# A change to a kernel

A Trainium2 kernel in raw Bass. Each change is traced through the code before it is run; then its result is given, and at the end why.

## The inputs

From the reference program:

~~~python
kernel_name = 'mk_gnn_preln_d4_gnn_r32_b6d6f2'
~~~

The reference program's inputs, by name, type and shape:

~~~text
x: float32 [3125, 128]
src: int32 [53125]
dst: int32 [53125]
edge_weight: float32 [53125]
L0_gnn_W: float32 [128, 256]
L0_gnn_b: float32 [128]
L1_gnn_W1: float32 [257, 128]
L1_gnn_b1: float32 [128]
L1_gnn_W2: float32 [128, 128]
L1_gnn_b2: float32 [128]
L1_gnn_U1: float32 [256, 128]
L1_gnn_c1: float32 [128]
L1_gnn_U2: float32 [128, 128]
L1_gnn_c2: float32 [128]
L2_gnn_W_emb: float32 [128, 128]
L2_gnn_b_emb: float32 [128]
L2_gnn_W1: float32 [128, 256]
L2_gnn_att_src1: float32 [2, 128]
L2_gnn_att_dst1: float32 [2, 128]
L2_gnn_b1: float32 [256]
L2_gnn_W2: float32 [256, 128]
L2_gnn_att_src2: float32 [1, 128]
L2_gnn_att_dst2: float32 [1, 128]
L2_gnn_b2: float32 [128]
L3_gnn_Wl1: float32 [128, 128]
L3_gnn_bl1: float32 [128]
L3_gnn_Wr1: float32 [128, 128]
L3_gnn_Wl2: float32 [128, 128]
L3_gnn_bl2: float32 [128]
L3_gnn_Wr2: float32 [128, 128]
~~~

## The kernel

This version passes the check below. Parts that the changes do not touch are left out, as marked.

~~~python
from contextlib import ExitStack
import numpy as np
import concourse.bass as bass
from concourse import mybir
N, D, E = 3125, 128, 53125
P = 125
W = N // P
EDGES = 128
TILES = -(-E // EDGES)
STEPS = TILES + W - 1
SK, SJ = 110, 4
Q = 20
QW = -(-N // Q)
NP = QW * Q
CSTEPS = TILES + QW - 1
CK, CJ = 52, 11
GCN_ROUNDS, GCN_STEPS, CNT_PER_ROUND = 44, 10, 13
TABLES = 5
GE = TABLES * EDGES
MSG_ROUNDS, MSG_SLOTS, HALF = 55, 8, 4
SUM_BANKS = (1, 2, 3, 6)
GROUP = 5
GROUPS = W // GROUP
GC = GROUP * P
KEEP = 12
BIG = 3.0e38
SLOPE = 0.2
# ... lines 28 to 30 left out
ALU = mybir.AluOpType
ACT = mybir.ActivationFunctionType
AX = mybir.AxisListType
RMAX = bass.bass_isa.ReduceOp.max
STAGES = (("steps", SJ), ("counts", CJ),
# ... lines 36 to 43 left out
def before(stage):
    n = 0
    for name, rounds in STAGES:
        if name == stage:
            return n
        n += rounds
    raise KeyError(stage)
def after(stage):
    return before(stage) + dict(STAGES)[stage]
def gnn(nc, a, out):
    ctx = ExitStack()
    with ctx:
        def sb(name, shape, dt=f32):
            return ctx.enter_context(nc.sbuf_tensor(name, shape, dt))
        sems = {}
        def sig(name):
            if name not in sems:
                sems[name] = ctx.enter_context(nc.semaphore(name))
            return sems[name]
        def dram(name, shape, dt=f32):
            return nc.dram_tensor(name, shape, dt).ap()
# ... lines 65 to 72 left out
        rows_d = [dram(f"rows{n}_d", [2, N]) for n in range(3)]
        agg_d = [dram(f"agg{n}_d", [N, D]) for n in range(2)]
        k_d = dram("k_d", [P, (W - KEEP) * NP], f16)
        def nodes(ap):
            return ap.rearrange("(w p) d -> p w d", p=P)
        K = sb("K", [128, W, NP], f16)
        U = sb("U", [128, 11100])
# ... lines 80 to 84 left out
        bias = sb("bias", [128, 9, D])
# ... lines 86 to 91 left out
        KA = K[:, KEEP:, :].rearrange("p b d -> p (b d)").bitcast(f32)
        def carve(arena, words):
            at = [0]
            def take(*shape, dt=f32):
                size = int(np.prod(shape))
                need = size if dt in (f32, i32) else -(-size // 2)
                assert at[0] + need <= words, (at[0], need, words)
                v = arena[:, at[0]:at[0] + need]
                at[0] += need
                if dt is not f32:
                    v = v.bitcast(dt)[:, 0:size]
                if len(shape) == 2:
                    v = v.rearrange("p (a b) -> p a b", a=shape[0])
                elif len(shape) == 3:
                    v = v.rearrange("p (a b c) -> p a b c", a=shape[0], b=shape[1])
                return v
            return take
        UWORDS, KWORDS = 11100, (W - KEEP) * NP // 2
        take = carve(U, UWORDS)
        SRC = take(STEPS, dt=i32)
        LAST = take(STEPS)
        IK, CIK = take(STEPS, dt=i32), take(CSTEPS, dt=i32)
        SRCF = take(STEPS)
        WT = take(STEPS)
        KEY, SLO = take(CSTEPS, dt=f16), take(CSTEPS, dt=f16)
        HN = take(W, D)
# ... lines 118 to 122 left out
        take = carve(U, UWORDS)
        take(3 * STEPS + CSTEPS)
        macc = take(W, D + 1)
        MG = take(MSG_SLOTS, D)
        lasthot = take(MSG_SLOTS, P)
        Qc = take(MSG_SLOTS, D)
        take = carve(wts[:, :, :].rearrange("p a b -> p (a b)"), 8 * D)
# ... lines 130 to 132 left out
        take = carve(rowv_all, 4 * W)
        take(2 * W)
        again, spare = take(TABLES), take(1)
        take = carve(KA, KWORDS)
        X, H, Y, T, HT, QU = (take(W * D) for _ in range(6))
        w3 = lambda v: v.rearrange("p (w d) -> p w d", w=W)
        mrhs = [Y[:, n * 512:(n + 1) * 512] for n in range(2)]
        dlb = [Y[:, (2 + n) * 512:(3 + n) * 512] for n in range(2)]
        penb = [Y[:, (4 + n) * 512:(5 + n) * 512] for n in range(2)]
        relu, scan = T[:, 0:512], T[:, 512:1024]
        back = T[:, 1024:1024 + HALF * (D + 1)].rearrange("p (s c) -> p s c", s=HALF)
        take = carve(KA, KWORDS)
        st_i = take(SJ, 4 * EDGES, dt=i32)
        st_w = take(SJ, EDGES)
        st_f = [take(SJ, EDGES) for _ in range(4)]
        ct_i = take(CJ, 2 * EDGES, dt=i32)
        ct_f = [take(CJ, EDGES) for _ in range(5)]
        ct_q = take(CJ, EDGES, dt=i32)
        tl_i = take(TILES, dt=i32)
        tl_f = [take(TILES) for _ in range(5)]
        tl_q = take(TILES, dt=i32)
        stp = take(SJ, 6)
        ctp = take(CJ, 6)
        stp_i, ctp_i = take(2, SJ, dt=i32), take(2, CJ, dt=i32)
        take = carve(U, UWORDS)
        xw = take(W, D + 1)
        cols = take(12, W)
        AB = take(2, GC)
        zs = take(5, GC)
        r2 = take(3, GC)
        yg = take(GROUP, D)
        att = take(2, D)
        take = carve(U, UWORDS)
        take(W * (D + 1) + 12 * W + 2 * GC)
        ATT_T = take(W * D)
        macc_att = ATT_T[:, 0:N]
        take = carve(U, UWORDS)
        V1, V2, V3 = take(W * (D + 1)), take(W * D), take(N)
        hs1 = U[:, 0:W * (3 * D + 2) // 2].bitcast(bf16).rearrange("p (w c) -> p w c", w=W)
        hs2 = U[:, UWORDS - W * (3 * D + 2) // 2:UWORDS].bitcast(bf16).rearrange("p (w c) -> p w c", w=W)
        S1, S2 = U[:, 0:W * D], U[:, W * D:2 * W * D]
        S3 = U[:, 2 * W * D:2 * W * D + N]
        H3 = U[:, UWORDS - W * D:UWORDS]
        sg0 = U[:, 5000:5000 + GROUP * D].rearrange("p (w d) -> p w d", w=GROUP)
        sg1 = U[:, 0:GROUP * D].rearrange("p (w d) -> p w d", w=GROUP)
        PS = ctx.enter_context(nc.psum_tensor("PS", [128, 8, 512], f32))
        mm = PS[:, 0:2, :].rearrange("p b (j c) -> p (b j) c", c=128)
        KB = K[:, 0:KEEP, :].rearrange("p b d -> p (b d)").bitcast(f32)
        take = carve(KB, KEEP * NP // 2)
        X0, T0 = (take(W * D) for _ in range(2))
        H0 = HN[:, :, :].rearrange("p w d -> p (w d)")
        gathered = [sig(f"gathered{n}") for n in range(MSG_SLOTS)]
        tabled = [sig(f"tabled{n}") for n in range(TABLES)]
        block = ctx.enter_context(nc.Block())
        def wide(v):
            return v[0:P, 0:W * D].rearrange("p (w d) -> p w d", w=W)
        def over_features(v):
            return v.unsqueeze(2).to_broadcast([P, W, D])
        def over_windows(v):
            return v.unsqueeze(1).to_broadcast([P, W, D])
        @block.sync
        def _(sp):
            def loads(name, *pairs):
                for dst, src in pairs:
                    sp.dma_start(dst, src).then_inc(sig(name), 16)
# ... lines 198 to 203 left out
            for t in range(TABLES):
                for w0 in range(0, W, 9):
                    w1 = min(w0 + 9, W)
                    loads("tables_zero", (sum_d[t][w0 * P:w1 * P].rearrange("(w p) d -> p w d", p=P), bias[0:P, 0:w1 - w0]))
            sp.wait_ge(sig("windows_made"), 2)
            loads("windows_out", (win_d.rearrange("(p j) -> p j", p=SK), stp_i[0:SK, 1, :]),
                  (cwin_d.rearrange("(p j) -> p j", p=CK), ctp_i[0:CK, 1, :]))
            sp.wait_ge(sig("windows_out"), 32)
            loads("windows_in", (IK[0:1], win_d.unsqueeze(0)), (CIK[0:1], cwin_d.unsqueeze(0)))
            sp.wait_ge(sig("h_made"), 1)
            loads("h0_out", (nodes(h0_d), wide(H0)))
# ... lines 215 to 219 left out
            def edge_rows(q, half):
                part = lambda v: v[bass.ds(q * TABLES, TABLES), :].rearrange("s e -> (s e)")
                sp.dma_start(dst_hot[half][0:P], part(dl_d).partition_broadcast(P)).then_inc(sig(f"edges_in{half}"), 16)
                sp.dma_start(src_row[half], part(src_d).partition_broadcast(128)).then_inc(sig(f"edges_in{half}"), 16)
# ... lines 224 to 226 left out
            with sp.Fori(1, GCN_ROUNDS) as r:
                for half in range(2):
                    sp.wait_ge(sig("summed"), r * GCN_STEPS + half * TABLES)
                    sp.sem_inc(sig("half_seen"), 1)
                    sp.wait_ge(sig("index_ready"), r * 2 + half)
                    edge_rows(r * 2 + half, half)
            sp.wait_ge(sig("cnt_added"), CSTEPS + 2)
# ... lines 234 to 251 left out
            loads("qrow_in", (QU[P:P + 1].rearrange("p (w d) -> p w d", w=W),
                              a["L1_wrow"].unsqueeze(1).to_broadcast([1, W, D])))
            sp.wait_ge(sig("dense_copied"), after("msg_P"))
            loads("p_out", (nodes(p_d), wide(Y)))
            def message_rows(q, half):
                part = lambda v: v[bass.ds(q * HALF, HALF), :].rearrange("s e -> (s e)")
                sem = sig(f"rows_in{half}")
                sp.dma_start(dlb[half][0:P], part(dl_d).partition_broadcast(P)).then_inc(sem, 16)
                sp.dma_start(penb[half], part(pen_d).partition_broadcast(128)).then_inc(sem, 16)
                sp.dma_start(mrhs[half][P:P + 1], part(w_d).unsqueeze(0)).then_inc(sem, 16)
            sp.wait_ge(sig("p_out"), 16)
            for half in range(2):
                message_rows(half, half)
            with sp.Fori(1, MSG_ROUNDS) as r:
                for half in range(2):
                    sp.wait_ge(sig("scan_ready"), r * 2 + half)
# ... lines 268 to 275 left out
                loads("xw_out", (nodes(xw_d[n]), wide((Y, H)[n])))
            sp.wait_ge(sig("x_out"), 16)
            sp.wait_ge(sig("xw_out"), 32)
            loads("k_in", (K[0:P, KEEP:, :].rearrange("p b d -> p (b d)"), k_d))
            loads("wts3_in", *[(wts[:, 5 + n, :], a[b]) for n, b in enumerate(("L3_Wl1", "L3_Wr1", "L3_Wl2"))])
            def store_out(sp, u, g):
                sp.wait_ge(sig("outs_free"), u * GROUPS + g + 1)
                loads("o_out", (o_d[u][g * GC:(g + 1) * GC, :].rearrange("(w p) d -> p w d", p=P), yg[0:P]))
            for u in range(3):
                if u < 2:
                    if u:
                        sp.wait_ge(sig("outs_ready"), GROUPS * u)
                    loads("xw_in", (xw[0:P, :, 0:D], nodes(xw_d[u])))
                    if u:
                        sp.wait_ge(sig("outs_free"), GROUPS * u)
                else:
                    sp.wait_ge(sig("outs_free"), GROUPS * u)
                loads("att_in", *[(att[0:P, n, :], a[b].partition_broadcast(P))
                                  for n, b in enumerate((f"L2_src{u}", f"L2_dst{u}"))])
                sp.wait_ge(sig("dense_copied"), after(f"rows{u}"))
                loads("rowsAB_out", (rows_d[u].rearrange("a (w p) -> (a w) p", p=P),
                                     yg[0:2 * W].rearrange("p a b -> p (a b)")[:, 0:P]))
                sp.wait_ge(sig("rowsAB_out"), 16 * (u + 1))
                for g in range(GROUPS):
                    if g:
                        sp.wait_ge(sig("exp_ready"), (u * GROUPS + g) * W)
                    loads("ab_in", (AB[0:P], rows_d[u][:, g * GC:(g + 1) * GC].unsqueeze(0).to_broadcast([P, 2, GC])))
                    if g:
                        store_out(sp, u, g - 1)
                store_out(sp, u, GROUPS - 1)
                if u == 1:
                    sp.wait_ge(sig("o_out"), 16 * 2 * GROUPS)
                    loads("o_in", (wide(V1), nodes(o_d[0])))
                    sp.wait_ge(sig("dense_copied"), after("gat_o0T"))
                    loads("o_in", (wide(V1), nodes(o_d[1])))
            sp.wait_ge(sig("dense_copied"), after("gat_x2"))
            loads("wts4_in", (wts[:, 0, :], a["L3_Wr2"]))
            sp.wait_ge(sig("o_out"), 16 * 3 * GROUPS)
            loads("x3_in", (wide(S1), nodes(x_d)), (wide(H3), nodes(o_d[2])))
            sp.wait_ge(sig("x3_made"), 1)
            loads("x3_out", (nodes(x_d), wide(S1)))
            sp.wait_ge(sig("h_made"), 4)
            loads("h3_out", (nodes(h3_d), wide(H3)))
            for v in range(2):
                for g in range(GROUPS):
                    sp.wait_ge(sig("sg_ready"), GROUP * (v * GROUPS + g + 2))
                    loads("agg_out", (agg_d[v][g * GC:(g + 1) * GC, :].rearrange("(w p) d -> p w d", p=P),
                                      (sg0, sg1)[v][0:P]))
                sp.wait_ge(sig("agg_out"), 16 * GROUPS * (v + 1) + 1)
                loads("s_in", (wide(S1), nodes(agg_d[v])))
                sp.wait_ge(sig("dense_copied"), after(f"sage{v + 1}_aT"))
                loads("s_in", (wide(S1), nodes((h3_d, g3_d)[v])))
                if v == 0:
                    sp.wait_ge(sig("g3_made"), 1)
                    loads("g3_out", (nodes(g3_d), wide(S1)))
            sp.wait_ge(sig("dense_copied"), after("sage2_out"))
            loads("x4_in", (wide(S2), nodes(x_d)))
            sp.wait_ge(sig("x4_made"), 1)
            loads("stored", (nodes(out), wide(S1)))
            sp.wait_ge(sig("stored"), 16)
        @block.gpsimd
        def _(pool):
            for name, free in (("msg_used", MSG_SLOTS), ("sums_added", HALF),
                               ("csum_ready", 2), ("cnt_copied", 2), ("cnt_added", 2), ("z_used", GROUP), ("sg_ready", GROUP),
                               ("picked_ready", 2), ("picked_copied", 2), ("summed", TABLES), ("rows_ready", 2), ("agg_out", 1),
                               ("relu_done", 1), ("msg_ready", 1), ("scan_ready", 1), ("back_ready", 1),
                               ("back_copied", 1), ("carried", 1), ("index_ready", 1), ("sums_ready", 1)):
                pool.sem_inc(sig(name), free)
            pool.wait_ge(sig("bias_zero"), 1)
            for t in range(TABLES):
                for half in range(2):
                    rows_ = slice(half * EDGES // 2, (half + 1) * EDGES // 2)
                    pool.dma_start(sum_d[t][N:][rows_], bias[rows_, 0, :]).then_inc(tabled[t], 16)
            def gather(dst, rows, index, sem):
                pool.indirect_dma_start(dst, None, rows, bass.IndirectOffsetOnAxis(ap=index, axis=0)).then_inc(sem, 16)
            pool.wait_ge(sig("windows_made"), 2)
            for j in range(SJ):
                gather(st_i[0:SK, j, :], a["edges"], stp_i[0:SK, 0, j:j + 1], sig("tiles_in"))
                gather(st_w[0:SK, j, :], a["weights"], stp_i[0:SK, 0, j:j + 1], sig("tiles_in"))
            for j in range(CJ):
                gather(ct_i[0:CK, j, :], a["ends"], ctp_i[0:CK, 0, j:j + 1], sig("ctiles_in"))
            pool.wait_ge(sig("h0_out"), 16)
            pool.memset(KB, 0.0).then_inc(sig("k_zero"), 1)
            pool.wait_ge(sig("tables_zero"), 16 * 3 * TABLES)
            with pool.Fori(0, GCN_ROUNDS) as r:
                for half in range(2):
                    for t in range(TABLES):
                        k = r * GCN_STEPS + (half * TABLES + t)
                        pool.wait_ge(sig("rows_ready"), k + 3)
                        pool.wait_ge(tabled[t], r * 32 + 16 * (half + 2))
                        pool.wait_ge(sig("index_ready"), r * 2 + (half + 2))
                        pool.sem_inc(sig("row_seen"), 1)
                        pool.indirect_dma_start(sum_d[t], bass.IndirectOffsetOnAxis(ap=index[:, half * TABLES + t:half * TABLES + (t + 1)], axis=0),
                                                rows[:, t, :], None, compute_op=ALU.add).then_inc(tabled[t], 16)
            pool.wait_ge(sig("p_out"), 16)
            with pool.Fori(0, MSG_ROUNDS) as r:
                for n in range(MSG_SLOTS):
                    k = r * MSG_SLOTS + n
                    pool.wait_ge(sig("msg_used"), k + 1)
                    pool.tensor_copy(index[:, n:n + 1], SRC[:, bass.ds(k, 1)]).then_inc(sig("index_copied"), 1)
                    pool.wait_ge(sig("index_copied"), k + 1)
                    pool.sem_inc(sig("index_seen"), 1)
# ... lines 378 to 382 left out
        def _(act):
            def copy_round(n, pairs, func=ACT.Copy, **kw):
                act.wait_ge(sig("dense_ready"), n + 1)
                for i, (dst, src) in enumerate(pairs):
                    ins = nc.scalar.activation(dst, src, func, **kw)
                ins.then_inc(sig("dense_copied"), 1)
            def turned(stage, dst):
                for g in range(GROUPS):
                    copy_round(before(stage) + g,
                               [(dst[:, g * GC:(g + 1) * GC].rearrange("p (w n) -> p w n", w=GROUP), mm[:, 0:GROUP, 0:P])])
            def straight(stage, dst):
                for g in range(GROUPS):
                    copy_round(before(stage) + g, [(dst[0:P, g * GROUP:(g + 1) * GROUP, 0:D], mm[0:P, 0:GROUP, :])])
            def roots(n):
                act.wait_ge(sig("root_in"), n)
                nc.scalar.activation(rowv[:, 1, :], rowv[:, 1, :], ACT.Sqrt).then_inc(sig("root_out"), 1)
            roots(1)
# ... lines 400 to 403 left out
            with act.Fori(0, GCN_ROUNDS) as r:
                def picked_copy(s):
                    k = r * GCN_STEPS + s
                    act.wait_ge(sig("picked_ready"), k + 3)
                    act.wait_ge(sig("summed"), k + (TABLES - 1))
                    nc.scalar.activation(picked[:, s % 2, :], PS[:, 2 + s % 2, 0:D], ACT.Copy)\
                        .then_inc(sig("picked_copied"), 1)
                def row_copy(s):
                    k = r * GCN_STEPS + s
                    act.wait_ge(sig("summed"), k + (TABLES + 1))
                    act.wait_ge(tabled[s % TABLES], r * 32 + 16 * (s // TABLES + 2))
                    nc.scalar.activation(rows[:, s % TABLES, :], PS[:, 6 + s % 2, 0:D], ACT.Copy)\
                        .then_inc(sig("rows_ready"), 1)
                for j in range(CNT_PER_ROUND):
# ... lines 418 to 421 left out
                    m = r * CNT_PER_ROUND + j
                    act.wait_ge(sig("csum_ready"), m + 3)
                    act.wait_ge(sig("cnt_added"), m + (1 if j else 2))
                    nc.scalar.activation(cnt[0:P, j % 2, :], PS[0:P, 4 + j % 2, 0:W * Q], ACT.Copy)\
                        .then_inc(sig("cnt_copied"), 1)
# ... lines 427 to 433 left out
            straight("msg_Q", wide(QU))
            act.wait_ge(sig("qrow_in"), 16)
            act.wait_ge(sig("windows_in"), 32)
            act.wait_ge(sig("macc_zero"), 1)
            def windows_act(r):
                return nc.values_load_multi_w_load_instructions(
                    IK[0:1, bass.ds(r * MSG_SLOTS, MSG_SLOTS)], engines=[mybir.EngineType.Activation], min_val=0, max_val=W - 1,
                    skip_runtime_bounds_check_because="steps' windows lie in this range by their construction")[1]
            def projections(window, half):
                for s in range(HALF):
                    n = half * HALF + s
                    nc.scalar.activation(Qc[0:P + 1, n, :], QU[0:P + 1].rearrange("p (w d) -> p w d", w=W)
                                         [:, bass.ds(window[n], 1), :].rearrange("p a d -> p (a d)"), ACT.Copy)\
                        .then_inc(sig("q_copied"), 1)
            def relu_half(r, half):
                act.wait_ge(sig("pre_ready"), r * 2 + (half + 1))
                act.wait_ge(sig("msg_ready"), r * 2 + (half + 1))
                nc.scalar.activation(relu, PS[:, 4, :], ACT.Relu, bias=bcol[:, 0:1]).then_inc(sig("relu_done"), 1)
            def copy_back(r, half):
                act.wait_ge(sig("back_ready"), r * 2 + (half + 2))
                act.wait_ge(sig("sums_ready"), r * MSG_SLOTS + (half * HALF + 1))
                nc.scalar.activation(back[:, :, 0:D], PS[:, 0, :].rearrange("p (s d) -> p s d", s=HALF), ACT.Copy)\
                    .then_inc(sig("back_copied"), 1)
            window = windows_act(0)
            projections(window, 0)
            projections(window, 1)
            relu_half(0, 0)
            with act.Fori(0, MSG_ROUNDS - 1) as r:
                window = windows_act(r + 1)
                for half, after_ in ((0, (r, 1)), (1, (r + 1, 0))):
                    projections(window, half)
                    relu_half(*after_)
                    copy_back(r, half)
            relu_half(MSG_ROUNDS - 1, 1)
            copy_back(MSG_ROUNDS - 1, 0)
            copy_back(MSG_ROUNDS - 1, 1)
            turned("msg_aT", T)
            for g in range(GROUPS):
                copy_round(before("msg_u") + g,
                           [(QU[:, g * GC:(g + 1) * GC].rearrange("p (w n) -> p w n", w=GROUP), mm[:, 0:GROUP, 0:P])],
                           ACT.Relu, bias=bcol[:, 1:2])
            straight("msg_out", wide(Y))
            roots(4)
            turned("gat_hT", HT)
            straight("gat_emb", wide(Y))
            turned("gat_eT", T)
            straight("gat_x0", wide(Y))
            straight("gat_x1", wide(H))
            for u in range(3):
                copy_round(before(f"rows{u}"), [(yg[0:2 * W].rearrange("p a b -> p (a b)")[:, 0:P], mm[0:2 * W, 0, 0:P])])
                for g in range(GROUPS):
                    act.wait_ge(sig("ab_in"), 16 * (u * GROUPS + g + 1))
                    with act.Fori(0, GROUPS) as q:
                        for c in range(GROUP):
                            n = q * GROUP + (u * W * GROUPS + g * W + c)
                            b = q * GROUP + c
                            act.wait_ge(sig("z_used"), n + 1)
                            if c >= 3:
                                act.wait_ge(sig("min_ready"), n - 2)
                            nc.scalar.activation(zs[0:P, c, :], AB[0:P, 0, :], ACT.Relu, scale=-1.0,
                                                 bias=cols[0:P, 9, bass.ds(b, 1)])
                            nc.scalar.activation(r2[0:P, c % 3, :], AB[0:P, 1, :], ACT.Relu, scale=-1.0,
                                                 bias=cols[0:P, 10, bass.ds(b, 1)]).then_inc(sig("pair_ready"), 1)
                        for c in range(GROUP):
                            n = q * GROUP + (u * W * GROUPS + g * W + c)
                            act.wait_ge(sig("min_ready"), n + 1)
                            nc.scalar.activation(zs[0:P, c, :], zs[0:P, c, :], ACT.Exp, scale=-1.0).then_inc(sig("exp_ready"), 1)
                if u == 1:
                    for n, dst in enumerate((V3, V2)):
                        act.wait_ge(sig("elu_in"), n + 1)
                        nc.scalar.activation(V2[0:P], V2[0:P], ACT.Exp).then_inc(sig("elu_out"), 1)
                        turned(f"gat_o{n}T", dst)
                    straight("gat_x2", xw)
            roots(5)
            for v in range(2):
                with act.Fori(0, GROUPS) as g:
                    for w in range(GROUP):
                        i = g * GROUP + (v * W + w)
                        act.wait_ge(sig("sage_ready"), i + 1)
                        if w == 0:
                            act.wait_ge(sig("agg_out"), g * 16 + (v * GROUPS * 16 + 1))
                        nc.scalar.activation((sg0, sg1)[v][0:P, w, :], PS[0:P, 3 + w, 2 * D:3 * D], ACT.Copy)\
                            .then_inc(sig("third_copied"), 1)
                turned(f"sage{v + 1}_aT", S2)
                turned(f"sage{v + 1}_hT", S3)
                straight(f"sage{v + 1}_out", wide(S1))
        @block.vector
        def _(dve):
            v_ = nc.vector
            step = sig("dve_step")
            done = [0]
            def link(ins):
                done[0] += 1
                ins.then_inc(step, 1)
                dve.wait_ge(step, done[0])
            def root(n, out):
                dve.wait_ge(sig("root_out"), n)
                if out is not None:
                    link(v_.tensor_scalar_max(rowv[:, 1, :], rowv[:, 1, :], out))
                link(v_.reciprocal(rowv[:, 1, :], rowv[:, 1, :]))
            def normalise(x, h, t, n):
                link(v_.tensor_reduce(rowv[:, 0, :], x, AX.X, ALU.add))
                link(v_.tensor_scalar_mul(rowv[:, 0, :], rowv[:, 0, :], 1.0 / D))
                link(v_.tensor_tensor(h, x, over_features(rowv[:, 0, :]), ALU.subtract))
                link(v_.tensor_tensor(t, h, h, ALU.mult))
                link(v_.tensor_reduce(rowv[:, 1, :], t, AX.X, ALU.add))
                v_.tensor_scalar(rowv[:, 1, :], rowv[:, 1, :], 1.0 / D, 1e-5, ALU.mult, ALU.add)\
                    .then_inc(sig("root_in"), 1)
                root(n, None)
                link(v_.tensor_tensor(h, h, over_features(rowv[:, 1, :]), ALU.mult))
                v_.tensor_scalar_max(h, h, 0.0).then_inc(sig("h_made"), 1)
            v_.memset(bias[:, :, :], 0.0).then_inc(sig("bias_zero"), 1)
            dve.wait_ge(sig("x_in"), 16)
            normalise(wide(X0), wide(H0), wide(T0), 1)
            def quotient(q, v, by, r, qi):
                link(v_.tensor_scalar_mul(qi, v, 1.0 / by))
                link(v_.tensor_copy(q, qi))
                link(v_.scalar_tensor_tensor(r, q, -float(by), v, ALU.mult, ALU.add))
                link(v_.scalar_tensor_tensor(q, r, 0.0, q, ALU.is_ge, ALU.add))
                link(v_.scalar_tensor_tensor(q, r, float(by), q, ALU.is_ge, ALU.add))
                link(v_.tensor_scalar_add(q, q, -1.0))
# ... lines 555 to 578 left out
            link(v_.tensor_tensor(f[2], part(st_i, 1), part(st_i, 2), ALU.is_equal))
            v_.tensor_scalar(f[2], f[2], -1.0, BIG, ALU.add, ALU.mult).then_inc(sig("step_rows"), 1)
            dve.wait_ge(sig("ctiles_in"), 16 * CJ)
            f = [v[0:CK] for v in ct_f]
# ... lines 583 to 598 left out
            dve.wait_ge(sig("windows_in"), 32)
            def windows_of(row, at, n, last):
                return nc.values_load_multi_w_load_instructions(
                    row[0:1, bass.ds(at, n)], engines=[mybir.EngineType.DVE], min_val=0, max_val=last,
                    skip_runtime_bounds_check_because="steps' windows lie in this range by their construction")[1]
            with dve.Fori(0, GCN_ROUNDS) as r:
                dve.wait_ge(sig("tables_zero"), 16 * 3 * TABLES)
                cwindow = windows_of(CIK, r * CNT_PER_ROUND, CNT_PER_ROUND, QW - 1)
                def destinations(half):
                    dve.wait_ge(sig(f"edges_in{half}"), r * 32 + 32)
                    v_.tensor_scalar(dst_hot[half][0:P], dst_hot[half][0:P], pidx[0:P], None, ALU.is_equal)\
                        .then_inc(sig("dst_hot_ready"), 1)
                def sources(s):
                    k = r * GCN_STEPS + s
                    half, t = divmod(s, TABLES)
                    row = src_row[half][:, t * EDGES:(t + 1) * EDGES]
                    dve.wait_ge(sig("summed"), k + 1)
                    if t == 0:
                        dve.wait_ge(sig("index_ready"), r * 2 + (half + 1))
                    v_.tensor_scalar(same[:, t, :], row, SRCF[:, bass.ds(k, 1)], WT[:, bass.ds(k, 1)],
                                     ALU.is_equal, ALU.mult).then_inc(sig("same_ready"), 1)
                    v_.scalar_tensor_tensor(bias[:, 1 + t, :], row, SRCF[:, bass.ds(k, 1)], earlier, ALU.is_equal, ALU.mult,
                                            accum_out=again[:, t:t + 1]).then_inc(sig("again_made"), 1)
                def indices(half):
                    dve.wait_ge(sig("again_made"), r * GCN_STEPS + (half + 1) * TABLES)
                    v_.tensor_scalar(again, again, 0.0, spare, ALU.is_gt, ALU.mult).then_inc(sig("spare_made"), 1)
                    dve.wait_ge(sig("spare_made"), r * 2 + (half + 1))
                    for t in range(TABLES):
                        dve.wait_ge(tabled[t], r * 32 + 16 * (half + 1))
                    v_.tensor_tensor(index[:, half * TABLES:(half + 1) * TABLES], again, SRCF[:, bass.ds(r * GCN_STEPS + half * TABLES, TABLES)],
                                     ALU.max).then_inc(sig("index_ready"), 1)
                def count_hots(j):
                    m = r * CNT_PER_ROUND + j
                    dve.wait_ge(sig("csum_ready"), m + (1 if j else 2))
                    v_.tensor_scalar(khot[:, j % 2, :], keys[:, :], KEY[:, bass.ds(m, 1)], None, ALU.is_equal)
                    v_.tensor_scalar(slohot[:, j % 2, 0:P], keys[:, 0:P], SLO[:, bass.ds(m, 1)], None, ALU.is_equal)\
                        .then_inc(sig("chot_ready"), 1)
                def add_counts(j):
                    m = r * CNT_PER_ROUND + j
                    dve.wait_ge(sig("cnt_copied"), m + 3)
                    dve.wait_ge(sig("cnt_added"), m + 2)
                    part = K[0:P, :, bass.ds(cwindow[j] * Q, Q)]
                    v_.tensor_tensor(part, part, cnt[0:P, j % 2, :].rearrange("p (b d) -> p b d", b=W), ALU.add)\
                        .then_inc(sig("cnt_added"), 1)
# ... lines 643 to 654 left out
            X_, H_, Y_, T_ = wide(X), wide(H), wide(Y), wide(T)
# ... lines 656 to 674 left out
            def destination_hots(r, half):
                dve.wait_ge(sig(f"rows_in{half}"), r * 48 + 48)
                v_.tensor_scalar(mrhs[half][0:P], dlb[half][0:P], pidx[0:P], None, ALU.is_equal)\
                    .then_inc(sig("mrhs_ready"), 1)
            def last_hots(r, half):
                for s in range(HALF):
                    n = half * HALF + s
                    v_.tensor_scalar(lasthot[:, n, :], ramp[:, 0:P], LAST[:, bass.ds(r * MSG_SLOTS + n, 1)], None,
                                     ALU.is_equal).then_inc(sig("last_ready"), 1)
            def running_max(r, half):
                q = r * 2 + half
                dve.wait_ge(sig("msg_ready"), q + 2)
                dve.wait_ge(sig("back_ready"), q + 1)
                dve.wait_ge(sig("carried"), q + 1)
                v_.tensor_tensor_scan(scan, penb[half], PS[:, 5, :], carry[:, 0:1], ALU.add, ALU.max)\
                    .then_inc(sig("scan_ready"), 1)
                dve.wait_ge(sig("scan_ready"), q + 2)
                v_.tensor_copy(carry[:, :], scan[:, HALF * EDGES - 1:HALF * EDGES]).then_inc(sig("carried"), 1)
            def add_maxima(r, half, window):
                for s in range(HALF):
                    n = half * HALF + s
                    dve.wait_ge(sig("sums_ready"), r * MSG_SLOTS + (n + 2))
                    dve.wait_ge(sig("sums_added"), r * MSG_SLOTS + (n + HALF))
                    part = macc[0:P, bass.ds(window[n], 1), :].rearrange("p a d -> p (a d)")
                    v_.tensor_tensor(part, part, PS[0:P, SUM_BANKS[s], 0:D + 1], ALU.add).then_inc(sig("sums_added"), 1)
# ... lines 700 to 724 left out
            dve.wait_ge(sig("dense_copied"), after("gat_emb"))
            v_.tensor_tensor(Y_, Y_, over_windows(bias[0:P, 3, :]), ALU.add).then_inc(sig("emb_made"), 1)
            c = lambda n: cols[0:P, n, :]
            for u in range(3):
                if u < 2:
                    dve.wait_ge(sig("xw_in"), 16 * (u + 1))
                else:
                    dve.wait_ge(sig("dense_copied"), after("gat_x2"))
                dve.wait_ge(sig("att_in"), 32 * (u + 1))
                v_.memset(xw[0:P, :, D:D + 1], 1.0)
                for n in range(2):
                    link(v_.tensor_tensor(wide(ATT_T), xw[0:P, :, 0:D], over_windows(att[0:P, n, :]), ALU.mult))
                    link(v_.tensor_reduce(c(n), wide(ATT_T), AX.X, ALU.add))
                link(v_.tensor_reduce(scal[0:P, 0:1], c(0), AX.X, ALU.max))
                link(v_.tensor_reduce(scal[0:P, 1:2], c(0), AX.X, ALU.min))
                v_.tensor_scalar_mul(scal[0:P, 1:2], scal[0:P, 1:2], -1.0).then_inc(sig("range_in"), 1)
                dve.wait_ge(sig("range_out"), u + 1)
                link(v_.tensor_tensor(scal[0:P, 4:5], scal[0:P, 2:3], scal[0:P, 3:4], ALU.add))
                link(v_.tensor_scalar_max(scal[0:P, 5:6], scal[0:P, 4:5], 1e-30))
                link(v_.reciprocal(scal[0:P, 5:6], scal[0:P, 5:6]))
                link(v_.tensor_scalar(c(2), c(0), scal[0:P, 3:4], scal[0:P, 5:6], ALU.add, ALU.mult))
                link(v_.tensor_scalar_min(c(2), c(2), 1.0))
                if u == 0:
                    dve.wait_ge(sig("k_in"), 16)
                    for b in range(W):
                        part = K[0:P, b, b * P:(b + 1) * P]
                        link(v_.tensor_tensor(part, part, ident[0:P, 0:P], ALU.add))
                v_.memset(macc_att[0:P], 0.0).then_inc(sig("max_step"), 1)
                with dve.Fori(0, W) as b:
                    dve.wait_ge(sig("max_step"), b + (u * (W + 1) + 1))
                    v_.scalar_tensor_tensor(macc_att[0:P], K[0:P, bass.ds(b, 1), 0:N].rearrange("p a d -> p (a d)"),
                                            cols[0:P, 2, bass.ds(b, 1)], macc_att[0:P], ALU.min, ALU.max)\
                        .then_inc(sig("max_step"), 1)
                for g in range(GROUPS):
                    dve.wait_ge(sig("max_turned"), u * GROUPS + g + 1)
                    v_.tensor_reduce(cols[0:P, 3, g * GROUP:(g + 1) * GROUP], mm[0:P, 0:GROUP, 0:P], AX.X, ALU.max)\
                        .then_inc(sig("max_reduced"), 1)
                dve.wait_ge(sig("max_reduced"), (u + 1) * GROUPS)
                link(v_.tensor_scalar(c(4), c(3), scal[0:P, 4:5], scal[0:P, 3:4], ALU.mult, ALU.subtract))
                link(v_.tensor_tensor(c(5), c(4), c(1), ALU.add))
                link(v_.scalar_tensor_tensor(c(6), c(5), SLOPE, c(5), ALU.mult, ALU.max))
                link(v_.tensor_tensor(c(7), c(1), c(6), ALU.subtract))
                link(v_.tensor_scalar_mul(c(9), c(0), -1.0))
                link(v_.tensor_scalar_mul(c(10), c(0), -SLOPE))
                v_.scalar_tensor_tensor(c(8), c(1), SLOPE, c(6), ALU.mult, ALU.subtract).then_inc(sig("ab_made"), 1)
                for g in range(GROUPS):
                    with dve.Fori(0, GROUPS) as q:
                        at = u * W * GROUPS + g * W
                        for i in range(GROUP):
                            n = q * GROUP + (at + i)
                            dve.wait_ge(sig("pair_ready"), n + 1)
                            v_.tensor_tensor(zs[0:P, i, :], zs[0:P, i, :], r2[0:P, i % 3, :], ALU.min)\
                                .then_inc(sig("min_ready"), 1)
                        for i in range(GROUP):
                            n = q * GROUP + (at + i)
                            dve.wait_ge(sig("exp_ready"), n + 1)
                            v_.tensor_tensor(zs[0:P, i, :], zs[0:P, i, :],
                                             K[0:P, bass.ds(q * GROUP + i, 1), g * GC:(g + 1) * GC]
                                             .rearrange("p a d -> p (a d)"), ALU.mult).then_inc(sig("z_ready"), 1)
                    dve.wait_ge(sig("outs_ready"), u * GROUPS + g + 1)
                    dve.wait_ge(sig("rowsAB_out"), 16 * (u + 1))
                    dve.wait_ge(sig("o_out"), 16 * (u * GROUPS + g))
                    link(v_.tensor_scalar_add(scal[0:P, 8:13], PS[0:P, 3:8, D], 1e-16))
                    link(v_.reciprocal(scal[0:P, 8:13], scal[0:P, 8:13]))
                    for w in range(GROUP):
                        ins = v_.scalar_tensor_tensor(yg[0:P, w, :], PS[0:P, 3 + w, 0:D], scal[0:P, 8 + w:9 + w],
                                                      bias[0:P, 4 + u, :], ALU.mult, ALU.add)
                    ins.then_inc(sig("outs_free"), 1)
                if u == 1:
                    for n in range(2):
                        dve.wait_ge(sig("o_in"), 16 * (n + 1))
                        va, vb = V1[0:P, 0:W * D], V2[0:P]
                        v_.tensor_scalar_min(vb, va, 0.0).then_inc(sig("elu_in"), 1)
                        dve.wait_ge(sig("elu_in"), n + 1)
                        link(v_.tensor_scalar_max(va, va, 0.0))
                        dve.wait_ge(sig("elu_out"), n + 1)
                        v_.scalar_tensor_tensor(va, vb, -1.0, va, ALU.add, ALU.add).then_inc(sig("elu_made"), 1)
            for b in range(W):
                part = K[0:P, b, b * P:(b + 1) * P]
                link(v_.tensor_tensor(part, part, ident[0:P, 0:P], ALU.subtract))
            dve.wait_ge(sig("x3_in"), 32)
            v_.tensor_tensor(wide(S1), wide(S1), wide(H3), ALU.add).then_inc(sig("x3_made"), 1)
            dve.wait_ge(sig("x3_made"), 1)
# ... lines 808 to 810 left out
            def split(src, parts):
                link(v_.tensor_copy(parts[0:P, :, 0:D], src))
                for n in range(1, 3):
                    link(v_.tensor_tensor(src, src, parts[0:P, :, (n - 1) * D:n * D], ALU.subtract))
                    link(v_.tensor_copy(parts[0:P, :, n * D:(n + 1) * D], src))
                v_.memset(parts[0:P, :, 3 * D:3 * D + 2], 1.0).then_inc(sig("parts_made"), 1)
            split(wide(H3), hs1)
            for v in range(2):
                with dve.Fori(0, GROUPS) as g:
                    n = 0
                    base = done[0]
# ... lines 822 to 824 left out
                        def chained(ins):
                            nonlocal n
                            n += 1
                            ins.then_inc(step, 1)
                            dve.wait_ge(step, g * (4 * GROUP) + (base + n))
# ... lines 830 to 849 left out
        def _(pe):
            mmul = nc.tensor.matmul
            def rounds(stage, ins, *ready):
                for name, value in ready:
                    pe.wait_ge(sig(name), value)
                for g in range(dict(STAGES)[stage]):
                    pe.wait_ge(sig("dense_copied"), before(stage) + g)
                    for last in ins(g):
                        pass
                    last.then_inc(sig("dense_ready"), 1)
            def turn(src):
                def ins(g):
                    for w in range(GROUP):
                        yield nc.tensor.transpose(mm[:, w, 0:P], src[0:P, g * GROUP + w, 0:D], ident[0:P, 0:P])
                return ins
            def project(*pairs):
                def ins(g):
                    for w in range(GROUP):
                        at = (g * GROUP + w) * P
                        for i, (nodes_T, block_) in enumerate(pairs):
                            yield mmul(mm[0:P, w, :], nodes_T[:, at:at + P], wts[:, block_, :],
                                       start=i == 0, stop=i == len(pairs) - 1)
                return ins
            def columns(views, size):
                def ins(j):
                    for i, v in enumerate(views):
                        yield nc.tensor.transpose(mm[:, i, 0:size], v[0:size, j, :], ident[0:size, 0:size])
                return ins
# ... lines 878 to 882 left out
            with pe.Fori(0, GCN_ROUNDS) as r:
# ... lines 884 to 886 left out
                def pick(s):
                    k = r * GCN_STEPS + s
                    half, t = divmod(s, TABLES)
                    pe.wait_ge(sig("dst_hot_ready"), r * 2 + (half + 1))
                    pe.wait_ge(sig("picked_copied"), k + 1)
                    mmul(PS[:, 2 + s % 2, 0:D], dst_hot[half][0:P, t * EDGES:(t + 1) * EDGES],
                         HN[0:P, bass.ds(window[s], 1), :].rearrange("p a d -> p (a d)"), start=True, stop=True)\
                        .then_inc(sig("picked_ready"), 1)
                def add_up(s):
                    k = r * GCN_STEPS + s
                    pe.wait_ge(sig("same_ready"), k + 1)
                    pe.wait_ge(sig("picked_copied"), k + 3)
                    pe.wait_ge(sig("rows_ready"), k + 1)
                    mmul(PS[:, 6 + s % 2, 0:D], same[:, s % TABLES, :], picked[:, s % 2, :],
                         start=True, stop=True).then_inc(sig("summed"), 1)
                for j in range(CNT_PER_ROUND):
                    m = r * CNT_PER_ROUND + j
                    pe.wait_ge(sig("chot_ready"), m + 1)
                    pe.wait_ge(sig("cnt_copied"), m + (1 if j else 2))
                    mmul(PS[0:P, 4 + j % 2, 0:W * Q], slohot[:, j % 2, 0:P], khot[:, j % 2, :], start=True, stop=True)\
                        .then_inc(sig("csum_ready"), 1)
# ... lines 908 to 930 left out
            def second_layer(r, half):
                pe.wait_ge(sig("relu_done"), r * 2 + (half + 2))
                pe.wait_ge(sig("scan_ready"), r * 2 + (half + 1))
                mmul(PS[:, 5, :], wts[:, 4, :], relu, start=True, stop=True).then_inc(sig("msg_ready"), 1)
            def turn_back(r, half):
                pe.wait_ge(sig("scan_ready"), r * 2 + (half + 2))
                pe.wait_ge(sig("back_copied"), r * 2 + (half + 1))
                for s in range(HALF):
                    last = nc.tensor.transpose(PS[:, 0, s * EDGES:(s + 1) * EDGES], scan[:, s * EDGES:(s + 1) * EDGES],
                                               ident[:, :])
                last.then_inc(sig("back_ready"), 1)
            def pick_last(r, half):
                pe.wait_ge(sig("back_copied"), r * 2 + (half + 2))
                for s in range(HALF):
                    n = half * HALF + s
                    pe.wait_ge(sig("last_ready"), r * MSG_SLOTS + (n + 1))
                    pe.wait_ge(sig("sums_added"), r * MSG_SLOTS + (n + 1))
                    mmul(PS[0:P, SUM_BANKS[s], 0:D + 1], lasthot[:, n, :], back[:, s, :], start=True, stop=True)\
                        .then_inc(sig("sums_ready"), 1)
            first_layer(0, 0)
            second_layer(0, 0)
# ... lines 952 to 964 left out
            def hidden(g):
                for w in range(GROUP):
                    at = (g * GROUP + w) * P
                    mmul(mm[:, w, 0:P], wts[:, 5, :], HT[:, at:at + P], start=True, stop=False)
                    yield mmul(mm[:, w, 0:P], wts[:, 6, :], T[:, at:at + P], start=False, stop=True)
# ... lines 970 to 977 left out
            for u in range(3):
# ... lines 979 to 988 left out
                def chunk(n, b, i, first):
                    pe.wait_ge(sig("z_ready"), n + 1)
                    rows = xw[0:P, b, :] if isinstance(b, int) else xw[0:P, bass.ds(b, 1), :].rearrange("p a d -> p (a d)")
                    for w in range(GROUP):
                        last = mmul(PS[0:P, 3 + w, 0:D + 1], zs[0:P, i, w * P:(w + 1) * P], rows,
                                    start=first, stop=False, skip_group_check=True)
                    last.then_inc(sig("z_used"), 1)
                    return last
                for g in range(GROUPS):
# ... lines 998 to 1001 left out
                    with pe.Fori(1, GROUPS) as q:
                        for i in range(GROUP):
                            chunk(q * GROUP + (at + i), q * GROUP + i, i, False)
                    pe.wait_ge(sig("z_used"), at + W + GROUP)
                    pe.sem_inc(sig("outs_ready"), 1)
                if u == 1:
# ... lines 1008 to 1025 left out
def kernel(**inputs):
# ... lines 1027 to 1038 left out
    arrays = {
# ... lines 1040 to 1043 left out
        "ramp": np.tile(np.arange(128, dtype=np.float32), (128, 1)),
        "keys": np.tile(np.arange(W * Q, dtype=np.float16), (128, 1)),
# ... lines 1046 to 1061 left out
    a = {k[3:]: nc.dram_tensor(k, v.shape, mybir.dt.from_np(v.dtype), kind="ExternalInput").ap() for k, v in arrays.items()}
    out = nc.dram_tensor("out", (N, D), f32, kind="ExternalOutput").ap()
# ... lines 1064 to 1067 left out
~~~

## The check

Each version is built for the chip and then run in the instruction-level simulator with its race detector on. The run must end, and the outputs must be finite and agree with the reference within bounds. A version can fail by a data race, a semaphore race, a deadlock, NaN or inf, wrong values, a read of memory that it has not written, or a refusal by the build. The simulator fills memory that was never written with NaN and refuses most reads of bytes that still belong to an earlier tile.

## Change 1, to the kernel above

~~~diff
--- before.py
+++ after.py
@@ -157,13 +157,13 @@
         take = carve(U, UWORDS)
         xw = take(W, D + 1)
         cols = take(12, W)
-        AB = take(2, GC)
-        zs = take(5, GC)
-        r2 = take(3, GC)
+        AB = [take(2, GC) for _ in range(2)]
+        zs = take(GROUP, GC)
+        r2 = take(GC)
         yg = take(GROUP, D)
         att = take(2, D)
         take = carve(U, UWORDS)
-        take(W * (D + 1) + 12 * W + 2 * GC)
+        take(W * (D + 1) + 12 * W + 4 * GC)
         ATT_T = take(W * D)
         macc_att = ATT_T[:, 0:N]
         take = carve(U, UWORDS)
@@ -297,11 +297,12 @@
                                      yg[0:2 * W].rearrange("p a b -> p (a b)")[:, 0:P]))
                 sp.wait_ge(sig("rowsAB_out"), 16 * (u + 1))
                 for g in range(GROUPS):
-                    if g:
-                        sp.wait_ge(sig("exp_ready"), (u * GROUPS + g) * W)
-                    loads("ab_in", (AB[0:P], rows_d[u][:, g * GC:(g + 1) * GC].unsqueeze(0).to_broadcast([P, 2, GC])))
-                    if g:
-                        store_out(sp, u, g - 1)
+                    if g > 1:
+                        sp.wait_ge(sig("exp_ready"), (u * GROUPS + g - 1) * W)
+                    loads("ab_in", (AB[g % 2][0:P], rows_d[u][:, g * GC:(g + 1) * GC].unsqueeze(0).to_broadcast([P, 2, GC])))
+                    if g > 1:
+                        store_out(sp, u, g - 2)
+                store_out(sp, u, GROUPS - 2)
                 store_out(sp, u, GROUPS - 1)
                 if u == 1:
                     sp.wait_ge(sig("o_out"), 16 * 2 * GROUPS)
@@ -339,7 +340,7 @@
                                ("csum_ready", 2), ("cnt_copied", 2), ("cnt_added", 2), ("z_used", GROUP), ("sg_ready", GROUP),
                                ("picked_ready", 2), ("picked_copied", 2), ("summed", TABLES), ("rows_ready", 2), ("agg_out", 1),
                                ("relu_done", 1), ("msg_ready", 1), ("scan_ready", 1), ("back_ready", 1),
-                               ("back_copied", 1), ("carried", 1), ("index_ready", 1), ("sums_ready", 1)):
+                               ("back_copied", 1), ("carried", 1), ("index_ready", 1), ("min_ready", 1), ("sums_ready", 1)):
                 pool.sem_inc(sig(name), free)
             pool.wait_ge(sig("bias_zero"), 1)
             for t in range(TABLES):
@@ -481,23 +482,32 @@
             straight("gat_x1", wide(H))
             for u in range(3):
                 copy_round(before(f"rows{u}"), [(yg[0:2 * W].rearrange("p a b -> p (a b)")[:, 0:P], mm[0:2 * W, 0, 0:P])])
+                def pair(g, q, c):
+                    n = q * GROUP + (u * W * GROUPS + g * W + c)
+                    b = q * GROUP + c
+                    act.wait_ge(sig("z_used"), n + 1)
+                    nc.scalar.activation(zs[0:P, c, :], AB[g % 2][0:P, 0, :], ACT.Relu, scale=-1.0,
+                                         bias=cols[0:P, 9, bass.ds(b, 1)])
+                    act.wait_ge(sig("min_ready"), n + 1)
+                    nc.scalar.activation(r2[0:P], AB[g % 2][0:P, 1, :], ACT.Relu, scale=-1.0,
+                                         bias=cols[0:P, 10, bass.ds(b, 1)]).then_inc(sig("pair_ready"), 1)
+                def exponential(g, q, c):
+                    act.wait_ge(sig("min_ready"), q * GROUP + (u * W * GROUPS + g * W + c + 2))
+                    nc.scalar.activation(zs[0:P, c, :], zs[0:P, c, :], ACT.Exp, scale=-1.0).then_inc(sig("exp_ready"), 1)
+                act.wait_ge(sig("ab_in"), 16 * (u * GROUPS + 1))
+                pair(0, 0, 0)
                 for g in range(GROUPS):
-                    act.wait_ge(sig("ab_in"), 16 * (u * GROUPS + g + 1))
-                    with act.Fori(0, GROUPS) as q:
+                    with act.Fori(0, GROUPS - 1) as q:
                         for c in range(GROUP):
-                            n = q * GROUP + (u * W * GROUPS + g * W + c)
-                            b = q * GROUP + c
-                            act.wait_ge(sig("z_used"), n + 1)
-                            if c >= 3:
-                                act.wait_ge(sig("min_ready"), n - 2)
-                            nc.scalar.activation(zs[0:P, c, :], AB[0:P, 0, :], ACT.Relu, scale=-1.0,
-                                                 bias=cols[0:P, 9, bass.ds(b, 1)])
-                            nc.scalar.activation(r2[0:P, c % 3, :], AB[0:P, 1, :], ACT.Relu, scale=-1.0,
-                                                 bias=cols[0:P, 10, bass.ds(b, 1)]).then_inc(sig("pair_ready"), 1)
-                        for c in range(GROUP):
-                            n = q * GROUP + (u * W * GROUPS + g * W + c)
-                            act.wait_ge(sig("min_ready"), n + 1)
-                            nc.scalar.activation(zs[0:P, c, :], zs[0:P, c, :], ACT.Exp, scale=-1.0).then_inc(sig("exp_ready"), 1)
+                            pair(g, *((q, c + 1) if c < GROUP - 1 else (q + 1, 0)))
+                            exponential(g, q, c)
+                    for c in range(GROUP):
+                        if c < GROUP - 1:
+                            pair(g, GROUPS - 1, c + 1)
+                        elif g < GROUPS - 1:
+                            act.wait_ge(sig("ab_in"), 16 * (u * GROUPS + g + 2))
+                            pair(g + 1, 0, 0)
+                        exponential(g, GROUPS - 1, c)
                 if u == 1:
                     for n, dst in enumerate((V3, V2)):
                         act.wait_ge(sig("elu_in"), n + 1)
@@ -767,20 +777,26 @@
                 link(v_.tensor_scalar_mul(c(9), c(0), -1.0))
                 link(v_.tensor_scalar_mul(c(10), c(0), -SLOPE))
                 v_.scalar_tensor_tensor(c(8), c(1), SLOPE, c(6), ALU.mult, ALU.subtract).then_inc(sig("ab_made"), 1)
+                def minimum(g, q, i):
+                    dve.wait_ge(sig("pair_ready"), q * GROUP + (u * W * GROUPS + g * W + i + 1))
+                    v_.tensor_tensor(zs[0:P, i, :], zs[0:P, i, :], r2[0:P], ALU.min).then_inc(sig("min_ready"), 1)
+                def counted(g, q, i):
+                    dve.wait_ge(sig("exp_ready"), q * GROUP + (u * W * GROUPS + g * W + i + 1))
+                    v_.tensor_tensor(zs[0:P, i, :], zs[0:P, i, :],
+                                     K[0:P, bass.ds(q * GROUP + i, 1), g * GC:(g + 1) * GC].rearrange("p a d -> p (a d)"),
+                                     ALU.mult).then_inc(sig("z_ready"), 1)
+                minimum(0, 0, 0)
                 for g in range(GROUPS):
-                    with dve.Fori(0, GROUPS) as q:
-                        at = u * W * GROUPS + g * W
+                    with dve.Fori(0, GROUPS - 1) as q:
                         for i in range(GROUP):
-                            n = q * GROUP + (at + i)
-                            dve.wait_ge(sig("pair_ready"), n + 1)
-                            v_.tensor_tensor(zs[0:P, i, :], zs[0:P, i, :], r2[0:P, i % 3, :], ALU.min)\
-                                .then_inc(sig("min_ready"), 1)
-                        for i in range(GROUP):
-                            n = q * GROUP + (at + i)
-                            dve.wait_ge(sig("exp_ready"), n + 1)
-                            v_.tensor_tensor(zs[0:P, i, :], zs[0:P, i, :],
-                                             K[0:P, bass.ds(q * GROUP + i, 1), g * GC:(g + 1) * GC]
-                                             .rearrange("p a d -> p (a d)"), ALU.mult).then_inc(sig("z_ready"), 1)
+                            minimum(g, *((q, i + 1) if i < GROUP - 1 else (q + 1, 0)))
+                            counted(g, q, i)
+                    for i in range(GROUP):
+                        if i < GROUP - 1:
+                            minimum(g, GROUPS - 1, i + 1)
+                        elif g < GROUPS - 1:
+                            minimum(g + 1, 0, 0)
+                        counted(g, GROUPS - 1, i)
                     dve.wait_ge(sig("outs_ready"), u * GROUPS + g + 1)
                     dve.wait_ge(sig("rowsAB_out"), 16 * (u + 1))
                     dve.wait_ge(sig("o_out"), 16 * (u * GROUPS + g))
~~~

### Trace

1. Hunks in order.
 - Carving: `AB` becomes a list of two [2, GC] buffers, `zs` stays 5 slots, `r2` shrinks from 3 slots to one, and the prefix before `ATT_T` grows by 2*GC.
 - Sync: the wait on `exp_ready` starts at g = 2, `ab_in` loads go to `AB[g % 2]`, and `store_out` lags by two groups.
 - Pool: `min_ready` gets a free count of 1.
 - Scalar: one software-pipelined sequence `pair`, `exponential`, with `pair` one item ahead across groups.
 - Vector: `minimum` one item ahead of `counted`, also across groups.

2. Space, in words of U (limit 11100): xw 3225, cols 300 (to 3525), AB 2500 (to 6025), zs 3125 (to 9150), r2 625 (to 9775), yg 640 (to 10415), att 256 (to 10671). The old total was also 10671, and yg and att keep their addresses. `ATT_T` runs 6025 to 9225 and `macc_att` 6025 to 9150. It fits.

3. Does the moved `ATT_T` touch something live? It covers all of zs and 75 words of r2, no part of AB. At the next u, the vector engine reaches it only after `outs_ready` of the last group, hence after the PE's reads of zs and after all pairs. In the other direction, `pair(0,0,0)` writes zs[0] after `ab_in`, which follows `rowsAB_out`, `dense_copied` of rows{u}, and the row columns made at `ab_made`; the max reduction ended before that in vector order. At u = 2 the vector engine waits for `after("gat_x2")`, so V2 and V3 (3225 to 9550) have been read. No overlap in time remains here.

4. Pipeline by hand, u = 0, g = 0. Item 0: `pair` waits `z_used` >= 1 (5 free) and `min_ready` >= 1 (1 free), then raises `pair_ready` to 1. Vector `minimum(0,0,0)` waits `pair_ready` 1 and raises `min_ready` to 2. Scalar then does pair 1: `z_used` >= 2, `min_ready` >= 2, so r2 is overwritten only after item 0's minimum read it. `exponential` 0 waits `min_ready` >= 0+2 = 2, right with the free count. Vector: minimum 1, then counted 0 on `exp_ready` 1.
 Middle item n = 12: pair 13 waits `z_used` >= 14, meaning item 8 consumed, the former holder of slot 3 (13 mod 5). Vector needs only counted 8 for that, which it did earlier. The order has no cycle.

5. Group edge, g = 0: in the tail, c = 4, the scalar engine waits `ab_in` >= 32, does pair(1,0,0) as item 25, then exponential 24. Vector does minimum 25 before counted 24. Item 25 needs `z_used` >= 26, item 20 consumed, which precedes. At g = 4, both sides skip the extra item, and the next u starts with `pair(0,0,0)` and `minimum(0,0,0)`. Counts stay 125 per u on both sides.

6. Can the late stores deadlock? Vector at the end of g = 1 waits `o_out` >= 16. Sync in trip g = 2 waits `exp_ready` >= 25, loads, then stores group 0 on `outs_free` 1. Vector gives that without needing a store. In trip g = 3 sync waits `exp_ready` 50; scalar's exponential 49 needs item 50's pair, thus `ab_in` 48, already issued in trip 2. Trip 4 waits 75, by (u*5 + 3)*25, and stores group 2. After the loop, groups 3 and 4 are stored. Closed: everything advances. The comparison `(u * GROUPS + g - 1) * W` at g = 2 gives 25, after the last read of AB[0] by group 0, so the reuse is ordered as well. For a new u, AB[0] is loaded after the last `outs_free` of u-1.

7. Now the loads. Sync runs, after `rowsAB_out`:
 `for g in range(GROUPS): if g > 1: sp.wait_ge(sig("exp_ready"), ...)`, then `loads("ab_in", (AB[g % 2][0:P], ...))`.
 At g = 0 no wait and one DMA; at g = 1 again no wait, no store, a second DMA. Both increment `ab_in` by 16 and both are in flight. Scalar waits `ab_in` >= 16 * (u * GROUPS + 1), so 16 for u = 0, before reading AB[0]. Could the increments of the second load meet that wait?

8. The Trainium skill, in "DMA: Bandwidth & Descriptors", says that a DMA's 16 counts come from engines that finish independently, that completion is not FIFO for an issuing engine, and that two DMAs in flight on one semaphore can let the wait for the first pass early. For example, 10 counts from load 0 and 6 from load 1 give 16 while parts of AB[0] are unlanded. Between the two loads nothing waits on `ab_in`, and no other semaphore separates them. The old code held load g = 1 behind `exp_ready` 25, itself behind scalar's wait for `ab_in` 16. That ordering is gone.

9. Is it only at the first pair of loads? Load g = 2 waits `exp_ready` 25, which follows scalar's `ab_in` >= 32 wait, so both earlier loads are complete. Load 3 waits `exp_ready` 50, after `ab_in` >= 48. Later loads are single in flight. At u = 1 the same fault recurs with 16*6 = 96, and at u = 2 with 176. Waits of 32, 112 and 192 need both loads and are sound.

10. Other new operands: `r2[0:P]` is a 2-D [125, 625] f32 view, as are the `zs` slices and `AB[g % 2][0:P, 0, :]`; `bass.ds` with plain integers selects items 20 to 24 in K and cols. All names are written before being read, given finished loads. The start of each group in `chunk` is in left-out lines; they are unchanged and not judged.

11. Weighing: space, slots, `min_ready` and deadlock close. The one fault is on `ab_in`: two unordered DMAs raise it while scalar waits for the first one's count alone. It stands on every schedule as a wait that different increments can meet; the possible early read of AB[0] follows from it. The forecast is a semaphore race, reported at the first `ab_in` wait of u = 0.

Verdict before the run: it fails with a semaphore race (chance of passing: 5 in 100).

### Result

The version failed with a semaphore race.

~~~text
SemaphoreRace: Activation (I-1291) waits for semaphore $156 ab_in >= 16, which can be met by SP (I-235) (incremented it to 16) and also by SP (I-236) (incremented it to 32): on hardware the wait may pass after either.
~~~

## Trying a fix

Steps 7 and 8 found this fault: I-235 and I-236 are SP's loads for g = 0 and g = 1, which nothing orders before Activation's wait I-1291 for 16. SP must hold the second load until `ab_in` has counted the first, for every u.

~~~diff
--- before.py
+++ after.py
@@ -300,4 +300,6 @@
                     if g > 1:
                         sp.wait_ge(sig("exp_ready"), (u * GROUPS + g - 1) * W)
+                    elif g:
+                        sp.wait_ge(sig("ab_in"), 16 * (u * GROUPS + g))
                     loads("ab_in", (AB[g % 2][0:P], rows_d[u][:, g * GC:(g + 1) * GC].unsqueeze(0).to_broadcast([P, 2, GC])))
                     if g > 1:
~~~

The wait before load 1 asks for 16, 96 and 176, so its increments come after those that Activation's wait counts. Load 0 is already issued and needs nothing from load 1, so SP cannot deadlock there. Both `AB` buffers are still filled ahead of any exponential. No space or count changes. The remaining risk is a second fault in the `min_ready` pipeline or the late stores, which the recount does not show. Chance of passing: 90 in 100.

The patched version passed the check.

The run confirms that SP's added wait removes the race; no chip ran it. It cures the fault with more order than needed: load 1 no longer overlaps load 0. One semaphore per `AB` buffer, with Activation's waits recounted, would keep that overlap. "Both `AB` buffers are still filled ahead of any exponential" is false: exponential 0 needs pair 1, which reads `AB[0]` alone, so load 1 may land later.

## Why change 1 failed

The deciding rule: an increment that a `>=` wait did not count is safe when ordered after the wait or after the counted increments; load 1's is ordered after neither. The Trainium skill's "DMA: Bandwidth & Descriptors" gives the reason: a DMA's engines finish independently. Before the change, `if g:` held the second load behind `exp_ready`, hence behind scalar's own `ab_in` wait. On a chip parts of `AB[0]` could be read before they land; this was not run.

The trace in hindsight. Steps 7 and 8 decided it, and step 9 correctly found the later recurrences and cleared the waits that need both loads. Step 10 is false in "selects items 20 to 24 in K and cols": plain integers select 20 to 24 in `K`, but in `cols` they select 0 and 21 to 24, since item 20 comes from the loop's `(q + 1, 0)`. That changes nothing. Step 8's split of 10 and 6 counts does not fit these loads: by the rule on the same skill page a transfer over 125 partitions uses 5 engines, and SP posts the other 11 counts at once, so the two loads can reach 16 before any of `AB[0]` has landed. The fault that step 8 names stands. Step 3's order from the vector engine's maxima to the rows stage rests on left-out tensor-engine lines. The patched version passed with the same carving, delayed stores and `min_ready` counts, which settles those doubts for the check. The failing run itself shows only the `ab_in` race.

To carry over. When a load is double-buffered by dropping the wait between its first two issues, check whether both DMAs raise one semaphore whose lower value a consumer waits for; give each load in flight its own semaphore, or issue the second only after the first load's full count or after the consumer's wait, or let the consumer wait for the count of both.
